# A change to a kernel

A Trainium2 kernel in raw Bass. Each change is traced through the code before it is run; then its result is given, and at the end why.

## The inputs

The reference program's inputs, by name, type and shape:

~~~text
x: float32 [96, 512]
src: int32 [1536]
dst: int32 [1536]
edge_type_2: int32 [1536]
edge_type_8: int32 [1536]
edge_weight: float32 [1536]
L0_gnn_Wq: float32 [512, 512]
L0_gnn_Wk: float32 [512, 512]
L0_gnn_Wv: float32 [512, 512]
L0_gnn_bq: float32 [512]
L0_gnn_bk: float32 [512]
L0_gnn_bv: float32 [512]
L1_gnn_basis1: float32 [30, 512, 512]
L1_gnn_att1: float32 [2, 30]
L1_gnn_gate_w1: float32 [2, 512, 1]
L1_gnn_root1: float32 [512, 512]
L1_gnn_bias1: float32 [512]
L1_gnn_basis2: float32 [30, 512, 512]
L1_gnn_att2: float32 [2, 30]
L1_gnn_gate_w2: float32 [2, 512, 1]
L1_gnn_root2: float32 [512, 512]
L1_gnn_bias2: float32 [512]
L2_gnn_W1: float32 [512, 1024]
L2_gnn_a_src1: float32 [4, 256]
L2_gnn_a_dst1: float32 [4, 256]
L2_gnn_b1: float32 [1024]
L2_gnn_W2: float32 [1024, 1024]
L2_gnn_a_src2: float32 [4, 256]
L2_gnn_a_dst2: float32 [4, 256]
L2_gnn_b2: float32 [1024]
L2_gnn_Wfc: float32 [1024, 512]
L2_gnn_bfc: float32 [512]
L3_gnn_basis0: float32 [4, 512, 512]
L3_gnn_comp0: float32 [8, 4]
L3_gnn_bias0: float32 [512]
L3_gnn_loop0: float32 [512, 512]
L3_gnn_basis1: float32 [4, 512, 512]
L3_gnn_comp1: float32 [8, 4]
L3_gnn_bias1: float32 [512]
L3_gnn_loop1: float32 [512, 512]
~~~

## The kernel

This version passes the check below. Parts that the changes do not touch are left out, as marked.

~~~python
from contextlib import ExitStack
import concourse.bass as bass
from concourse import mybir
F32 = mybir.dt.float32
BF16 = mybir.dt.bfloat16
I32 = mybir.dt.int32
ALU = mybir.AluOpType
ACT = mybir.ActivationFunctionType
X = mybir.AxisListType.X
N = 96
D = 512
E = 1536
P = 128
EC = E // P
KC = D // P
HEADS, HD = 8, 64
NB, NR = 30, 2
BLOCKS = 4
BP = NB * BLOCKS
GROUPS, STEPS = 4, 4
TILE = BLOCKS * GROUPS * STEPS
TILES = D // TILE
HALVES = 2
SLOTS = 8
LOOP_TILES = SLOTS // HALVES
GH, GC = 4, 256
GD = GH * GC
ET, EB = 8, 4
EPS = 1e-5
ABSENT = -1e30
ROW_BV, ROW_L1B, ROW_B1, ROW_B2, ROW_BFC, ROW_L3B = 0, 1, 3, 5, 7, 8
ROWS = 10
def gnn_blocks(nc, io, out):
    with ExitStack() as ctx:
        def sb(name, shape, dt=F32):
            return ctx.enter_context(nc.sbuf_tensor(name, shape, dt))
        def sem(name):
            return ctx.enter_context(nc.semaphore(name))
# ... lines 39 to 51 left out
        yT = sb("yT", [P, TILES, N])
        y_now = sb("y_now", [P, LOOP_TILES, N])
        w_sb = sb("w_sb", [P, 2, D])
        x = sb("x", [N, D])
# ... lines 56 to 64 left out
        bqk = sb("bqk", [1, 2, HD])
        gate_rows = sb("gate_rows", [2 * NR, D])
        gateT = sb("gateT", [P, KC, 2 * NR])
        edge_i = sb("edge_i", [P, 4, EC], I32)
        edge_f = sb("edge_f", [P, 4, EC])
        weight = sb("weight", [P, EC])
        comp = sb("comp", [P, 2, ET * EB])
        att_rows = sb("att_rows", [2 * NR, NB])
        att_p = sb("att_p", [BP, 2 * NR])
        same_block = sb("same_block", [BP, BLOCKS])
        att_w = sb("att_w", [BP, 2, 160])
        edge_area = sb("edge_area", [P, 3 * EC * N // 2])
        hots = edge_area[:].bitcast(BF16).rearrange("p (a e n) -> p a e n", a=3, e=EC)
        src_hot, dst_hot, src_hot0 = hots[:, 0], hots[:, 1], hots[:, 2]
        src_c = sb("src_c", [P, 2, N])
        mix3 = sb("mix3", [N, 2, 5 * N])
        is_rel0 = sb("is_rel0", [P, EC])
        has_edge = sb("has_edge", [N, N])
        relT = sb("relT", [N, NR, N])
        gat_count = sb("gat_count", [N, N])
        absent = sb("absent", [N, N])
        is_type = sb("is_type", [P, EC, ET])
        typed = sb("typed", [P, EC, EB, ET])
        coef = sb("coef", [P, EC, 2, EB])
        work = sb("work", [P, 2, 2 * EB * N])
        score = work[0:N, 0, 0:GH * N].rearrange("p (g s) -> p g s", g=GH)
        score2 = work[0:N, 0, GH * N:2 * GH * N].rearrange("p (g s) -> p g s", g=GH)
        alphaT = work[0:N, 1, 0:GH * N].rearrange("p (g s) -> p g s", g=GH)
        dot_out = [work[0:N, 1, GH * N:GH * N + GC], typed[0:N].rearrange("p e b t -> p (e b t)")[:, 0:GC]]
        expand = work[0:2 * NR, 1, GH * N + GC:GH * N + GC + BP].rearrange("p (b k) -> p b k", b=NB)
        avec_rows = work[0:LOOP_TILES].rearrange("p a f -> p (a f)")[:, 2 * N:16 * N].rearrange(
            "p (i f) -> p i f", i=2)[:, :, 0:D]
        al = sb("al", [N, 2, GH])
        stat = sb("stat", [N, 44])
        z_exp = sb("z_exp", [N, NR])
        gate = sb("gate", [N, NR])
        bank = [ctx.enter_context(nc.psum_tensor(f"bank{i}", [P, D], F32)) for i in range(8)]
        W1 = ring[:, 0, :].rearrange("p (k f) -> p k f", k=4)
        W2 = ring[:, 1:3, :].rearrange("p s (k f) -> p (s k) f", k=4)
        Wfc = ring[:, 3, :].rearrange("p (k f) -> p k f", k=8)
        conv_w = [[ring[:, slot, c * 4 * D:(c + 1) * 4 * D].rearrange("p (k f) -> p k f", k=KC) for slot, c in at]
                  for at in (((4, 0), (4, 1), (5, 0), (5, 1), (6, 0)), ((7, 0), (7, 1), (0, 0), (0, 1), (6, 1)))]
        names = """x_in edges_in rel_in wqk_in wv_in bias_in bqk_in rows_in avec_in gate_in att_in etype_in weight_in comp_in
            root1_in root2_in w1_in w1b_in w2_in w2b_in wfc_in b0a_in b0b_in loops_in b1a_in b1b_in out_done
            ident_ready iota_ready consts_ready edges_float hots_ready hot0_ready
            half_free w_copied y_ready contracted
            counts_done rel_ready edge_mask gat_mask
            ln_stats ln_var ln_rstd ln_centred h_ready hT_done hT_ready low_done low_ready high_done high_ready
            qk_done qk_ready v_done v_ready scores_done masked max_ready exp_ready att_norm att_turned att_turned_ready
            attn_done x_ready
            expand_ready attp_done attp_ready block_ready attw_zero attw_ready gateT_done gateT_ready
            gates_done z_ready gate_p1 gate_ready mixed_zero mixed_ready yT_done yT_a yT_ready agg_started
            coef_steps coef_ready hot_c_ready hot_w_ready hot_w_used mix_ready
            avec_done avec_ready
            bvec_done bvec_ready proj_done src_dots dst_dots diag_ready e_done softmax_step s_masked s_exp
            gat_h_ready alpha_ready gat_rcp alpha_turned alphaT_ready
            gat_out gat_low_ready gat_h2_ready gat_h3_ready
            fc_done zT_done zT_dve zT_act conv_done result_ready""".split()
        s = {n: sem(n) for n in names}
        half_in = [sem(f"half_in{i}") for i in range(SLOTS)]
        block = ctx.enter_context(nc.Block())
        def row(ap):
            return ap.rearrange("(a f) -> a f", a=1)
        def chunked(w):
            return w.rearrange("(k p) f -> p k f", p=P)
        BN, MEAN, VAR, VAR_EPS, RSTD, NEG_MAX, EXP_SUM, EXP_RCP, NEG_HALF = 32, 6, 7, 10, 11, 8, 9, 12, 16
        GAT_MAX, GAT_SUM, GAT_RCP = 20, 24, 28
        def pick(r, of=ROWS):
            return ident[0:of, r:r + 1].broadcast_to([of, N])
        def rstd_pow(pool, n):
            pool.wait_ge(s["consts_ready"], 1)
            pool.wait_ge(s["ln_var"], n)
            nc.gpsimd.tensor_tensor(stat[:, RSTD:RSTD + 1], stat[:, VAR_EPS:VAR_EPS + 1],
                                    stat[:, NEG_HALF:NEG_HALF + 1], ALU.pow).then_inc(s["ln_rstd"], 1)
        def copy_low(act, g):
            act.wait_ge(s["low_done"], g + 1)
            nc.scalar.copy(hT[:, 0:4, :], bank[3][:, 0:4 * N].rearrange("p (k n) -> p k n", k=4)
                           ).then_inc(s["low_ready"], 1)
        def evacuate(engine, head):
            to = gat_o[:, head * GC:(head + 1) * GC]
            ps = (bank[4], bank[4], bank[4], bank[5])[head][0:N, head % 2 * GC:(head % 2 + 1) * GC]
            scale = stat[:, GAT_RCP + head:GAT_RCP + head + 1]
            if engine is nc.scalar:
                return engine.activation(to, ps, ACT.Relu, scale=scale)
            return engine.tensor_scalar(to, ps, scale, 0.0, ALU.mult, ALU.max)
        def edge_coefficients(dve):
            dve.wait_ge(s["etype_in"], 16)
            dve.wait_ge(s["comp_in"], 32)
            dve.wait_ge(s["weight_in"], 16)
            nc.vector.tensor_copy(edge_f[:, 3, :], edge_i[:, 3, :]).then_inc(s["coef_steps"], 1)
            dve.wait_ge(s["coef_steps"], 1)
            nc.vector.tensor_tensor(is_type[:], edge_f[:, 3, :].unsqueeze(2).broadcast_to([P, EC, ET]),
                                    iota[:, 0:ET].unsqueeze(1).broadcast_to([P, EC, ET]), ALU.is_equal
                                    ).then_inc(s["coef_steps"], 1)
            dve.wait_ge(s["coef_steps"], 2)
            for layer in range(2):
                nc.vector.tensor_tensor(
                    typed[:], is_type[:].unsqueeze(2).broadcast_to([P, EC, EB, ET]),
                    comp[:, layer, :].rearrange("p (t b) -> p b t", t=ET).unsqueeze(1).broadcast_to([P, EC, EB, ET]),
                    ALU.mult).then_inc(s["coef_steps"], 1)
                dve.wait_ge(s["coef_steps"], 3 + 2 * layer)
                nc.vector.tensor_reduce(coef[:, :, layer, :], typed[:], X, ALU.add).then_inc(s["coef_steps"], 1)
                dve.wait_ge(s["coef_steps"], 4 + 2 * layer)
            both = coef[:].rearrange("p e l b -> p e (l b)")
            nc.vector.tensor_tensor(both, both, weight[:].unsqueeze(2).broadcast_to([P, EC, 2 * EB]), ALU.mult
                                    ).then_inc(s["coef_ready"], 1)
        def gat_softmax(dve, g, half):
            n = 2 * g + half + 1
            heads = slice(2 * half, 2 * half + 2)
            both = (2 * half, 2 * half + 1)
            sc, sc2 = score[:, heads, :], score2[:, heads, :]
            def step(ins, k):
                ins.then_inc(s["softmax_step"], 1)
                dve.wait_ge(s["softmax_step"], 2 * (n - 1) + k)
            def per_head(ap):
                return ap.unsqueeze(2).broadcast_to([N, 2, N])
            def every_head(ap):
                return ap.unsqueeze(1).broadcast_to([N, 2, N])
            def dots(side, done):
                for head in (2 * half, 2 * half + 1):
                    nc.vector.tensor_tensor_reduce(
                        out=dot_out[head % 2], in0=gat_bank(g, half)[0:N, head % 2 * GC:(head % 2 + 1) * GC],
                        in1=avec[:, 2 * g + side, head * GC:(head + 1) * GC], scale=1.0, scalar=0.0,
                        op0=ALU.mult, op1=ALU.add, accum_out=al[:, side, head:head + 1]).then_inc(s[done], 1)
            dve.wait_ge(s["avec_ready"], 8)
            dve.wait_ge(s["bvec_ready"], 4)
            dve.wait_ge(s["proj_done"], n)
            if n > 1:
                dve.wait_ge(s["dst_dots"], 2 * (n - 1))
            dots(0, "src_dots")
            dve.wait_ge(s["src_dots"], 2 * n)
            nc.vector.tensor_tensor(sc, every_head(ident[0:N, 0:N]), per_head(al[:, 0, heads]), ALU.mult
                                    ).then_inc(s["diag_ready"], 1)
            dots(1, "dst_dots")
            dve.wait_ge(s["dst_dots"], 2 * n)
            dve.wait_ge(s["e_done"], n)
            step(nc.vector.tensor_tensor(sc, bank[5][0:N, 2 * half * N:(2 * half + 2) * N].rearrange("p (g n) -> p g n", g=2),
                                         per_head(al[:, 1, heads]), ALU.add), 1)
            step(nc.vector.scalar_tensor_tensor(out=sc2, in0=sc, scalar=0.2, in1=sc, op0=ALU.mult, op1=ALU.max), 2)
            for m, head in enumerate(both):
                nc.vector.tensor_tensor_reduce(
                    out=score[:, head, :], in0=score2[:, head, :], in1=absent[:], scale=-1.0, scalar=-2 * ABSENT,
                    op0=ALU.add, op1=ALU.min, accum_out=stat[:, GAT_MAX + head:GAT_MAX + head + 1]
                    ).then_inc(s["s_masked"], 1)
            cols = slice(half * D, (half + 1) * D)
            nc.vector.tensor_tensor(gat_h[:, cols], gat_bank(g, half)[0:N, :], bvec[:, g, cols], ALU.add
                                    ).then_inc(s["gat_h_ready"], 1)
            for m, head in enumerate(both):
                dve.wait_ge(s["s_exp"], 2 * (n - 1) + m + 1)
                nc.vector.tensor_tensor_reduce(
                    out=score2[:, head, :], in0=score[:, head, :], in1=gat_count[:], scale=1.0, scalar=0.0,
                    op0=ALU.mult, op1=ALU.add, accum_out=stat[:, GAT_SUM + head:GAT_SUM + head + 1]
                    ).then_inc(s["alpha_ready"], 1)
            dve.wait_ge(s["alpha_ready"], 2 * n)
            nc.vector.reciprocal(stat[:, GAT_RCP + both[0]:GAT_RCP + both[0] + 2],
                                 stat[:, GAT_SUM + both[0]:GAT_SUM + both[0] + 2]).then_inc(s["gat_rcp"], 1)
        def gat_bank(g, half):
            return bank[((0, 1), (7, 2))[g][half]]
        def basis_product(pe, layer, it, u, half):
            slot = HALVES * u + half
            pe.wait_ge(half_in[slot], it * 16 + (layer * TILES // LOOP_TILES + 1) * 16)
            for step in range(STEPS // HALVES):
                q = half * (STEPS // HALVES) + step
                for j in range(GROUPS):
                    c = (j * (STEPS // HALVES) + step) * D
                    mm = nc.tensor.matmul(bank[u % 2][32 * j:32 * j + 32, :],
                                          att_w[:, layer, q * 32:(q + 1) * 32], ring[0:BP, slot, c:c + D],
                                          start=(q == 0), stop=(q == STEPS - 1))
            mm.then_inc(s["half_free"], 1)
        def contract(pe, layer, it, u):
            mm_tile = it * LOOP_TILES + (layer * TILES + u + 1)
            pe.wait_ge(s["w_copied"], mm_tile)
            pe.wait_ge(s["y_ready"], mm_tile)
            nc.tensor.matmul(bank[2][0:N, :], y_now[:, u, :], w_sb[:, u % 2, :], start=False, stop=True,
                             skip_group_check=True).then_inc(s["contracted"], 1)
        def open_edge_mixes(pe):
            pe.wait_ge(s["yT_ready"], 2)
            for n in range(2):
                nc.tensor.matmul(bank[6 + n][0:N, 0:EB * N], ident[0:1, 1:N + 1],
                                 ones[0:1, :].unsqueeze(1).broadcast_to([1, EB, N]), start=True, stop=True,
                                 skip_group_check=True)
        def edge_mix(pe, c, b):
            pe.wait_ge(s["hot_c_ready"], c + 1)
            pe.wait_ge(s["hot_w_ready"], c + 1)
            for n in range(2):
                mm = nc.tensor.matmul(bank[6 + n][0:N, 0:EB * N], src_c[:, b, :],
                                      work[:, b, n * EB * N:(n + 1) * EB * N], start=False, stop=True,
                                      skip_group_check=True)
            mm.then_inc(s["hot_w_used"], 1)
        def gat_vector(pe, it, u):
            nc.tensor.matmul(bank[3 + u % 2][0:N, :],
                             pick(u, LOOP_TILES), avec_rows[:, bass.ds(it, 1), :], start=True, stop=True).then_inc(s["avec_done"], 1)
        def bias_bank(g):
            return bank[(4, 3, 4, 5)[g]]
        def gat_biases(pe, gs):
            for g in gs:
                if g >= 2:
                    pe.wait_ge(s["bvec_ready"], g - 1)
                nc.tensor.matmul(bias_bank(g)[0:N, :], pick(ROW_B1 + g), rows[:], start=True, stop=True
                                 ).then_inc(s["bvec_done"], 1)
        def biases_out(act, gs):
            for g in gs:
                act.wait_ge(s["bvec_done"], g + 1)
                nc.scalar.copy(bvec[:, g // 2, (g % 2) * D:(g % 2 + 1) * D], bias_bank(g)[0:N, :]
                               ).then_inc(s["bvec_ready"], 1)
        def late_loads(sp):
            sp.dma_start(edge_i[:, 3, :], io["edge_type_8"].rearrange("(p c) -> p c", p=P)).then_inc(s["etype_in"], 16)
            sp.dma_start(weight[:], io["edge_weight"].rearrange("(p c) -> p c", p=P)).then_inc(s["weight_in"], 16)
            for layer in range(2):
                sp.dma_start(comp[:, layer, :], io[f"L3_gnn_comp{layer}"].rearrange("t b -> (t b)").partition_broadcast(P)
                              ).then_inc(s["comp_in"], 16)
            single = ((ROW_BFC, "L2_gnn_bfc"), (ROW_L3B, "L3_gnn_bias0"), (ROW_L3B + 1, "L3_gnn_bias1"))
            double = ((ROW_B1, io["L2_gnn_b1"]), (ROW_B2, io["L2_gnn_b2"]))
            for r, name in single:
                sp.dma_start(rows[r:r + 1, :], row(io[name])).then_inc(s["rows_in"], 16)
            for r, ap in double:
                sp.dma_start(rows[r:r + 2, :], ap.rearrange("(a f) -> a f", a=2)).then_inc(s["rows_in"], 16)
            sp.dma_start(root2, chunked(io["L1_gnn_root2"])).then_inc(s["root2_in"], 16)
        @block.sync
        def _(sp):
            sp.dma_start(x[:], io["x"]).then_inc(s["x_in"], 16)
            sp.dma_start(wqk[:, 0, :, :], chunked(io["L0_gnn_Wq"])[:, :, D - HD:D]).then_inc(s["wqk_in"], 16)
            sp.dma_start(wv, chunked(io["L0_gnn_Wv"])).then_inc(s["wv_in"], 16)
            sp.dma_start(wqk[:, 1, :, :], chunked(io["L0_gnn_Wk"])[:, :, D - HD:D]).then_inc(s["wqk_in"], 16)
            sp.dma_start(root1, chunked(io["L1_gnn_root1"])).then_inc(s["root1_in"], 16)
            for n, name in enumerate(("bq", "bk")):
                sp.dma_start(bqk[:, n, :], row(io[f"L0_gnn_{name}"])[:, D - HD:D]).then_inc(s["bqk_in"], 16)
            sp.dma_start(rows[ROW_BV:ROW_BV + 1, :], row(io["L0_gnn_bv"])).then_inc(s["bias_in"], 16)
            for r in range(2):
                sp.dma_start(rows[ROW_L1B + r:ROW_L1B + r + 1, :], row(io[f"L1_gnn_bias{r + 1}"])).then_inc(s["bias_in"], 16)
            for layer, basis in enumerate((io["L1_gnn_basis1"], io["L1_gnn_basis2"])):
                if layer:
                    late_loads(sp)
                view = basis.rearrange("b (t k j h q) o -> t h b k j (q o)", t=TILES, k=BLOCKS, j=GROUPS, h=HALVES)
                with sp.Fori(0, TILES // LOOP_TILES) as it:
                    for slot in range(SLOTS):
                        sp.wait_ge(s["half_free"], it * SLOTS + (layer * TILES * HALVES + slot + 1))
                        tile = view[bass.ds(it * LOOP_TILES + slot // HALVES, 1), slot % HALVES]
                        sp.dma_start(ring[0:BP, slot, :].rearrange("p (j f) -> p j f", j=GROUPS),
                                     tile.rearrange("t b k j f -> (t b) k j f")).then_inc(half_in[slot], 16)
            def slot_free(slot):
                sp.wait_ge(s["half_free"], 2 * TILES * HALVES + slot + 1)
            w1, w2 = chunked(io["L2_gnn_W1"]), chunked(io["L2_gnn_W2"])
# ... lines 308 to 316 left out
            def bases(to, basis, b):
                return sp.dma_start(to, basis[b:b + 2].rearrange("b (k p) f -> p (b k) f", p=P))
# ... lines 319 to 335 left out
        def _(pool):
            nc.gpsimd.memset(stat[0:1, 13:14], 0.0).then_inc(s["half_free"], SLOTS)
            nc.gpsimd.memset(stat[0:1, 14:15], 0.0).then_inc(s["contracted"], LOOP_TILES)
            nc.gpsimd.memset(stat[0:1, 15:16], 0.0).then_inc(s["hot_w_used"], 2)
            nc.gpsimd.iota(iota[:], [[1, N]], base=0, channel_multiplier=0,
                           allow_small_or_imprecise_dtypes=True).then_inc(s["iota_ready"], 1)
            nc.gpsimd.memset(ident[:], 0.0).then_inc(s["ident_ready"], 1)
            pool.wait_ge(s["ident_ready"], 1)
# ... lines 344 to 348 left out
            rstd_pow(pool, 1)
            nc.gpsimd.memset(mixed[:], 0.0).then_inc(s["mixed_zero"], 1)
            rstd_pow(pool, 2)
            pool.wait_ge(s["coef_ready"], 1)
            pool.wait_ge(s["avec_done"], 8)
            with pool.Fori(0, EC // 2) as it:
                for b in range(2):
                    pool.wait_ge(s["hot_w_used"], it * 2 + (b + 1))
                    nc.gpsimd.tensor_copy(src_c[:, b:b + 1, :], src_hot[:, bass.ds(it * 2 + b, 1), :]
                                          ).then_inc(s["hot_c_ready"], 1)
                    nc.gpsimd.tensor_tensor(
                        work[:, b, :].rearrange("p (c n) -> p c n", n=N),
                        dst_hot[:, bass.ds(it * 2 + b, 1), :].broadcast_to([P, 2 * EB, N]),
                        coef[:, bass.ds(it * 2 + b, 1), :, :].rearrange("p e l b -> p (e l b)").unsqueeze(2)
                        .broadcast_to([P, 2 * EB, N]),
                        ALU.mult).then_inc(s["hot_w_ready"], 1)
# ... lines 365 to 367 left out
        def _(act):
            for n, name in enumerate(("src", "dst")):
                act.dma_start(edge_i[:, n, :], io[name].rearrange("(p c) -> p c", p=P)).then_inc(s["edges_in"], 16)
            act.dma_start(edge_i[:, 2, :], io["edge_type_2"].rearrange("(p c) -> p c", p=P)).then_inc(s["rel_in"], 16)
            for layer in range(2):
                act.dma_start(att_rows[layer * NR:(layer + 1) * NR, :], io[f"L1_gnn_att{layer + 1}"]
                              ).then_inc(s["att_in"], 16)
                act.dma_start(gate_rows[layer * NR:(layer + 1) * NR, :],
                              io[f"L1_gnn_gate_w{layer + 1}"].rearrange("r f a -> r (f a)")).then_inc(s["gate_in"], 16)
            for n, name in enumerate(("a_src1", "a_dst1", "a_src2", "a_dst2")):
                act.dma_start(avec_rows[n % 2 * 2:n % 2 * 2 + 2, n // 2, :],
                              io[f"L2_gnn_{name}"].rearrange("g c -> (g c)").rearrange("(a f) -> a f", a=2)
                              ).then_inc(s["avec_in"], 16)
            act.wait_ge(s["qk_done"], 1)
            nc.scalar.copy(qk, bank[5][0:HD, 0:2 * N].rearrange("p (a n) -> p a n", a=2)).then_inc(s["qk_ready"], 1)
            act.wait_ge(s["v_done"], 1)
            nc.scalar.copy(v, bank[6][0:N, :]).then_inc(s["v_ready"], 1)
            act.wait_ge(s["max_ready"], 1)
            nc.scalar.activation(score[:, 1, :], score[:, 0, :], ACT.Exp, bias=stat[:, NEG_MAX:NEG_MAX + 1],
                                 accum_out=stat[:, EXP_SUM:EXP_SUM + 1]).then_inc(s["exp_ready"], 1)
            for layer in range(2):
                act.wait_ge(s["gates_done"], layer + 1)
                nc.scalar.activation(z_exp[:], bank[4][0:N, 0:NR], ACT.Exp, scale=-1.0).then_inc(s["z_ready"], 1)
                act.wait_ge(s["yT_done"], 2 * layer + 1)
                if layer:
                    act.wait_ge(s["y_ready"], TILES)
                nc.scalar.copy(yT[:, 0:4, :], bank[5][:, 0:4 * N].rearrange("p (t n) -> p t n", t=4)
                               ).then_inc(s["yT_a"], 1)
                if layer:
                    biases_out(act, range(0, 2))
                with act.Fori(0, TILES // LOOP_TILES) as it:
                    for u in range(LOOP_TILES):
                        act.wait_ge(s["half_free"], it * SLOTS + (SLOTS + HALVES * (layer * TILES + u + 1)))
                        nc.scalar.copy(w_sb[:, u % 2, :], bank[u % 2][:]).then_inc(s["w_copied"], 1)
                        if layer == 0:
                            act.wait_ge(s["avec_done"], it * LOOP_TILES + (u + 1))
                            nc.scalar.copy(early[0:N, :].rearrange("p (g f) -> p g f", g=8)
                                           [:, bass.ds(it * LOOP_TILES + u, 1), :],
                                           bank[3 + u % 2][0:N, :].unsqueeze(1)).then_inc(s["avec_ready"], 1)
            biases_out(act, range(2, 4))
            for g in range(2):
                for half in range(2):
                    n = 2 * g + half + 1
                    heads = slice(2 * half, 2 * half + 2)
                    if half:
                        copy_low(act, g)
                    for m, head in enumerate((2 * half, 2 * half + 1)):
                        act.wait_ge(s["s_masked"], 2 * (n - 1) + m + 1)
                        nc.scalar.activation(score[:, head, :], score[:, head, :], ACT.Exp, scale=-1.0,
                                             bias=stat[:, GAT_MAX + head:GAT_MAX + head + 1]).then_inc(s["s_exp"], 1)
                    act.wait_ge(s["alpha_turned"], n)
                    nc.scalar.copy(alphaT[:, heads, :],
                                   bank[6][0:N, 2 * half * N:(2 * half + 2) * N].rearrange("p (g n) -> p g n", g=2)
                                   ).then_inc(s["alphaT_ready"], 1)
                    act.wait_ge(s["gat_rcp"], n)
                    if half == 0:
                        act.wait_ge(s["gat_out"], 3 * g + 1)
                        for head in (0, 1):
                            evacuate(nc.scalar, head).then_inc(s["gat_low_ready"], 1)
                    else:
                        act.wait_ge(s["gat_out"], 3 * g + 3)
                        evacuate(nc.scalar, 3).then_inc(s["gat_h3_ready"], 1)
            for layer in range(2):
                for k in (1, 3):
                    act.wait_ge(s["zT_done"], layer * KC + k + 1)
                    nc.scalar.copy(zT[:, k, :], bank[3 + k][:, 0:5 * N]).then_inc(s["zT_act"], 1)
        @block.vector
        def _(dve):
            def norm_stats(part):
                nc.vector.bn_stats(stat[:, BN + 6 * part:BN + 6 * part + 6], x[:, part * GC:(part + 1) * GC]
                                   ).then_inc(s["ln_stats"], 1)
            def layer_norm(n):
                dve.wait_ge(s["ln_stats"], 3 * n - 1)
                nc.vector.bn_aggr(stat[:, MEAN:MEAN + 2], stat[:, BN:BN + 12]).then_inc(s["ln_stats"], 1)
                dve.wait_ge(s["ln_stats"], 3 * n)
                nc.vector.tensor_scalar(stat[:, VAR_EPS:VAR_EPS + 1], stat[:, VAR:VAR + 1], EPS, None, ALU.add
                                        ).then_inc(s["ln_var"], 1)
                nc.vector.tensor_scalar(h[:], x[:], stat[:, MEAN:MEAN + 1], 0.0, ALU.subtract, ALU.max
                                        ).then_inc(s["ln_centred"], 1)
                dve.wait_ge(s["ln_centred"], n)
                dve.wait_ge(s["ln_rstd"], n)
                nc.vector.tensor_scalar(h[:], h[:], stat[:, RSTD:RSTD + 1], None, ALU.mult).then_inc(s["h_ready"], 1)
            def copy_hT(n):
                dve.wait_ge(s["hT_done"], n)
                nc.vector.tensor_copy(hT[:, 0:4, :], bank[3][:, 0:4 * N].rearrange("p (k n) -> p k n", k=4)
                                      ).then_inc(s["hT_ready"], 1)
            dve.wait_ge(s["x_in"], 16)
            for part in range(2):
                norm_stats(part)
            layer_norm(1)
            dve.wait_ge(s["edges_in"], 32)
            nc.vector.tensor_copy(edge_f[:, 0:2, :], edge_i[:, 0:2, :]).then_inc(s["edges_float"], 1)
            dve.wait_ge(s["rel_in"], 16)
            nc.vector.tensor_copy(edge_f[:, 2, :], edge_i[:, 2, :]).then_inc(s["edges_float"], 1)
            dve.wait_ge(s["edges_float"], 2)
            nc.vector.tensor_scalar(is_rel0[:], edge_f[:, 2, :], 0.0, None, ALU.is_equal).then_inc(s["edges_float"], 1)
            dve.wait_ge(s["iota_ready"], 1)
            every_node = iota[:].unsqueeze(1).broadcast_to([P, EC, N])
            for n, hot in enumerate((src_hot, dst_hot)):
                nc.vector.tensor_tensor(hot, edge_f[:, n, :].unsqueeze(2).broadcast_to([P, EC, N]), every_node,
                                        ALU.is_equal).then_inc(s["hots_ready"], 1)
            dve.wait_ge(s["edges_float"], 3)
            dve.wait_ge(s["hots_ready"], 2)
            nc.vector.tensor_tensor(src_hot0, src_hot, is_rel0[:].unsqueeze(2).broadcast_to([P, EC, N]),
                                    ALU.mult).then_inc(s["hot0_ready"], 1)
            dve.wait_ge(s["ident_ready"], 2)
            nc.vector.tensor_reduce(same_block[:], ident[0:BP, 0:BP].rearrange("p (b k) -> p k b", k=BLOCKS), X, ALU.add
                                    ).then_inc(s["block_ready"], 1)
            nc.vector.memset(att_w[:], 0.0).then_inc(s["attw_zero"], 1)
            copy_hT(1)
# ... lines 478 to 495 left out
            dve.wait_ge(s["masked"], 1)
            nc.vector.tensor_reduce(stat[:, NEG_MAX:NEG_MAX + 1], score[:, 0, :], X, ALU.max, negate=True
                                    ).then_inc(s["max_ready"], 1)
            dve.wait_ge(s["exp_ready"], 1)
# ... lines 500 to 525 left out
            for layer in range(2):
                copy_hT(2 + layer)
                dve.wait_ge(s["z_ready"], layer + 1)
                nc.vector.tensor_scalar(gate[:], z_exp[:], 1.0, None, ALU.add).then_inc(s["gate_p1"], 1)
                dve.wait_ge(s["gate_p1"], layer + 1)
                nc.vector.reciprocal(gate[:], gate[:]).then_inc(s["gate_ready"], 1)
                dve.wait_ge(s["gate_ready"], layer + 1)
                dve.wait_ge(s["mixed_zero"], 1)
                for r in range(NR):
                    nc.vector.tensor_scalar(
                        mixed[:, r, :].rearrange("p (t s r k) -> p t s r k", t=TILES, r=NR, k=BLOCKS)[:, :, :, r, :],
                        h[:].rearrange("p (t k s) -> p t s k", t=TILES, k=BLOCKS),
                        gate[:, r:r + 1], None, ALU.mult).then_inc(s["mixed_ready"], 1)
                dve.wait_ge(s["yT_done"], 2 * layer + 2)
                nc.vector.tensor_copy(yT[:, 4:8, :], bank[6][:, 0:4 * N].rearrange("p (t n) -> p t n", t=4)
                                      ).then_inc(s["yT_ready"], 1)
                if layer:
                    edge_coefficients(dve)
                dve.wait_ge(s["yT_a"], layer + 1)
                dve.wait_ge(s["yT_ready"], layer + 1)
                with dve.Fori(0, TILES // LOOP_TILES) as it:
                    for u in range(LOOP_TILES):
                        dve.wait_ge(s["contracted"], it * LOOP_TILES + (layer * TILES + u + 1))
                        nc.vector.tensor_copy(y_now[:, u:u + 1, :], yT[:, bass.ds(it * LOOP_TILES + u, 1), :]
                                              ).then_inc(s["y_ready"], 1)
                dve.wait_ge(s["contracted"], LOOP_TILES + (layer + 1) * TILES)
                if layer == 0:
                    nc.vector.tensor_scalar(h[:], bank[2][0:N, :], 0.0, None, ALU.max).then_inc(s["h_ready"], 1)
# ... lines 554 to 559 left out
            for g in range(2):
# ... lines 561 to 566 left out
                for half in range(2):
                    gat_softmax(dve, g, half)
                dve.wait_ge(s["gat_rcp"], 2 * g + 2)
                dve.wait_ge(s["gat_out"], 3 * g + 2)
                evacuate(nc.vector, 2).then_inc(s["gat_h2_ready"], 1)
                dve.wait_ge(s["high_done"], g + 1)
                nc.vector.tensor_copy(hT[:, 4:8, :], bank[3][:, 0:4 * N].rearrange("p (k n) -> p k n", k=4)
# ... lines 574 to 595 left out
        def _(pe):
            def transposes(source, n, to, done):
                for k in range(4):
                    c = (n + k) * P
                    mm = nc.tensor.transpose(to[:, k * N:(k + 1) * N], source[:, c:c + P], ident[0:N, 0:N])
                mm.then_inc(s[done], 1)
# ... lines 602 to 608 left out
            for n in range(2):
                q_ps = bank[5][0:HD, n * N:(n + 1) * N]
                nc.tensor.matmul(q_ps, bqk[:, n, :], ones[0:1, :], start=True, stop=False)
                for k in range(KC):
                    mm = nc.tensor.matmul(q_ps, wqk[:, n, k, :], hT[:, k, :], start=False, stop=(k == KC - 1))
            mm.then_inc(s["qk_done"], 1)
            pe.wait_ge(s["hots_ready"], 2)
            pe.wait_ge(s["hot0_ready"], 1)
            for n, (left, right) in enumerate(((src_hot, dst_hot), (dst_hot, src_hot), (dst_hot, src_hot0))):
                for c in range(EC):
                    mm = nc.tensor.matmul(bank[4][0:N, n * N:(n + 1) * N], left[:, c, :], right[:, c, :],
                                          start=(c == 0), stop=(c == EC - 1))
            mm.then_inc(s["counts_done"], 1)
            pe.wait_ge(s["qk_ready"], 1)
            nc.tensor.matmul(bank[7][0:N, 0:N], qk[:, 0, :], qk[:, 1, :], start=True, stop=True).then_inc(s["scores_done"], 1)
            pe.wait_ge(s["bias_in"], 48)
            nc.tensor.matmul(bank[6][0:N, :], ones[0:1, :], rows[0:1, :], start=True, stop=False)
            pe.wait_ge(s["wv_in"], 16)
            for k in range(KC):
# ... lines 628 to 640 left out
            pe.wait_ge(s["att_turned_ready"], 1)
            nc.tensor.matmul(bank[5][0:N, 0:D - HD], uniform[:], v[:, 0:D - HD], start=True, stop=True)
            nc.tensor.matmul(bank[5][0:N, D - HD:D], alphaT[:, 0, :], v[:, D - HD:D], start=True, stop=True
                             ).then_inc(s["attn_done"], 1)
            for layer in range(2):
# ... lines 646 to 650 left out
                for k in range(KC):
                    mm = nc.tensor.matmul(bank[4][0:N, 0:NR], hT[:, k, :], gateT[:, k, layer * NR:(layer + 1) * NR],
                                          start=(k == 0), stop=(k == KC - 1))
                mm.then_inc(s["gates_done"], 1)
                pe.wait_ge(s["bias_in"], 48)
                nc.tensor.matmul(bank[2][0:N, :], pick(ROW_L1B + layer, ROW_B1), rows[0:ROW_B1, :], start=True, stop=True,
                                 skip_group_check=True)
                pe.wait_ge(s[f"root{layer + 1}_in"], 16)
                root = (root1, root2)[layer]
                for k in range(KC):
                    nc.tensor.matmul(bank[2][0:N, :], hT[:, k, :], root[:, k, :], start=False, stop=True,
                                     skip_group_check=True)
                pe.wait_ge(s["mixed_ready"], 2 * (layer + 1))
                pe.wait_ge(s["rel_ready"], 2)
                for t in range(TILES):
# ... lines 666 to 669 left out
                    if t % 4 == 3:
                        mm.then_inc(s["yT_done"], 1)
                pe.wait_ge(s["attw_ready"], 4)
                if layer == 0:
                    pe.wait_ge(s["avec_in"], 64)
                else:
                    pe.wait_ge(s["rows_in"], 16 * 5)
                    gat_biases(pe, range(0, 2))
                    open_edge_mixes(pe)
                rounds = TILES // LOOP_TILES
                mixes = ((0,), (1, 2), (3,), (4,))
                with pe.Fori(0, rounds) as it:
                    for u in range(LOOP_TILES):
                        basis_product(pe, layer, it, u, 0)
                        if u:
                            contract(pe, layer, it, u - 1)
                        if layer == 0:
                            gat_vector(pe, it, u)
                        else:
                            for n in mixes[u]:
                                edge_mix(pe, it * (EC // rounds) + n, n % 2)
                        basis_product(pe, layer, it, u, 1)
                    contract(pe, layer, it, LOOP_TILES - 1)
                    if layer:
                        edge_mix(pe, it * (EC // rounds) + EC // rounds - 1, 1)
                if layer == 0:
                    pe.wait_ge(s["avec_ready"], 8)
            def keep_clock(n, b):
                for _ in range(n):
                    nc.tensor.matmul(bank[b][0:N, :], src_hot[:, 0, :], hots[:, 1].rearrange("p e n -> p (e n)")[:, 0:D],
                                     start=True, stop=True)
            def proj(g, half, k):
                last = (3, 7)[g]
                mm = nc.tensor.matmul(gat_bank(g, half)[0:N, :], hT[:, k, :], (W1, W2)[g][:, k, half * D:(half + 1) * D],
                                      start=(k == 0), stop=(k == last))
                if k == last:
                    mm.then_inc(s["proj_done"], 1)
            def fc(part, k):
                cols = slice(part * GC, (part + 1) * GC)
                mm = nc.tensor.matmul(bank[part][0:N, 0:GC], hT[:, k, :], Wfc[:, k, cols], start=False, stop=(k == 7))
                if k == 7:
                    mm.then_inc(s["fc_done"], 1)
            def turn_low(g):
                pe.wait_ge(s["gat_low_ready"], 2 * (g + 1))
                transposes(gat_o, 0, bank[3], "low_done")
            def turn_high(g):
                pe.wait_ge(s["gat_h2_ready"], g + 1)
                pe.wait_ge(s["gat_h3_ready"], g + 1)
                transposes(gat_o, 4, bank[3], "high_done")
            def source_scores(g, half):
                n = 2 * g + half + 1
                pe.wait_ge(s["diag_ready"], n)
                nc.tensor.matmul(bank[5][0:N, 2 * half * N:(2 * half + 2) * N], ones[:],
                                 score[:, 2 * half:2 * half + 2, :].rearrange("p g n -> p (g n)"),
                                 start=True, stop=True).then_inc(s["e_done"], 1)
            def turn_weights(g, half):
                for head in (2 * half, 2 * half + 1):
                    pe.wait_ge(s["alpha_ready"], 4 * g + head + 1)
                    mm = nc.tensor.transpose(bank[6][0:N, head * N:(head + 1) * N], score2[:, head, :], ident[0:N, 0:N])
                mm.then_inc(s["alpha_turned"], 1)
            def weigh(g, half):
                pe.wait_ge(s["alphaT_ready"], 2 * g + half + 1)
                pe.wait_ge(s["gat_h_ready"], 2 * g + half + 1)
                if half:
                    pe.wait_ge(s["gat_low_ready"], 2 * (g + 1))
                for head in (2 * half, 2 * half + 1):
                    ps = (bank[4], bank[4], bank[4], bank[5])[head]
                    mm = nc.tensor.matmul(ps[0:N, head % 2 * GC:(head % 2 + 1) * GC], alphaT[:, head, :],
                                          gat_h[:, head * GC:(head + 1) * GC], start=True, stop=True)
                    if head:
                        mm.then_inc(s["gat_out"], 1)
            gat_biases(pe, range(2, 4))
            pe.wait_ge(s["h_ready"], 4)
# ... lines 743 to 787 left out
            for part in range(2):
                nc.tensor.matmul(bank[part][0:N, 0:GC], pick(ROW_BFC), rows[:, part * GC:(part + 1) * GC],
                                 start=True, stop=False)
            source_scores(1, 1)
            pe.wait_ge(s["low_ready"], 2)
# ... lines 793 to 806 left out
            for layer in range(2):
                parts = (((bank[7], slice(0, D)),), ((bank[2], slice(0, GC)), (bank[1], slice(GC, D))))[layer]
                for ps, cols in parts:
                    nc.tensor.matmul(ps[0:N, 0:D // len(parts)], pick(ROW_L3B + layer), rows[:, cols],
                                     start=True, stop=False)
                if layer == 0:
                    keep_clock(8, 2)
                pe.wait_ge(s["h_ready"], 5 + layer)
                pe.wait_ge(s["mix_ready"], 4)
                for k in range(KC):
                    nc.tensor.matmul(bank[3 + k][:, 0:5 * N], h[:, k * P:(k + 1) * P], mix3[:, layer, :],
                                     start=True, stop=True).then_inc(s["zT_done"], 1)
                for name in (("b0a_in", "b0b_in"), ("b1a_in", "b1b_in"))[layer]:
                    pe.wait_ge(s[name], 16)
                pe.wait_ge(s["loops_in"], 32)
                for part, (ps, cols) in enumerate(parts):
                    for k in range(KC):
                        pe.wait_ge(s[("zT_dve", "zT_act")[k % 2]], 2 * layer + k // 2 + 1)
# ... lines 825 to 829 left out
_OUTS = [((N, D), "float32")]
def kernel(**inputs):
# ... lines 832 to 837 left out
    for name in inputs:
        a = _np.ascontiguousarray(inputs[name])
        arrays[f"in_{name}_dram"] = a
        io[name] = nc.dram_tensor(f"in_{name}_dram", a.shape, _mybir.dt.from_np(a.dtype), kind="ExternalInput").ap()
    shape, dtype = _OUTS[0]
    result = nc.dram_tensor("out_0_dram", shape, _mybir.dt.from_np(_np.dtype(dtype)), kind="ExternalOutput").ap()
# ... lines 844 to 847 left out
~~~

## The check

Each version is built for the chip and then run in the instruction-level simulator with its race detector on. The run must end, and the outputs must be finite and agree with the reference within bounds. A version can fail by a data race, a semaphore race, a deadlock, NaN or inf, wrong values, a read of memory that it has not written, or a refusal by the build. The simulator fills memory that was never written with NaN and refuses most reads of bytes that still belong to an earlier tile.

## Change 1, to the kernel above

~~~diff
--- before.py
+++ after.py
@@ -113,7 +113,7 @@
             qk_done qk_ready v_done v_ready scores_done masked max_ready exp_ready att_norm att_turned att_turned_ready
             attn_done x_ready
             expand_ready attp_done attp_ready block_ready attw_zero attw_ready gateT_done gateT_ready
-            gates_done z_ready gate_p1 gate_ready mixed_zero mixed_ready yT_done yT_a yT_ready agg_started
+            gates_done z_ready gate_p1 gate_ready mixed_zero mixed_ready yT_done yT_a yT_ready
             coef_steps coef_ready hot_c_ready hot_w_ready hot_w_used mix_ready
             avec_done avec_ready
             bvec_done bvec_ready proj_done src_dots dst_dots diag_ready e_done softmax_step s_masked s_exp
@@ -181,13 +181,19 @@
             def every_head(ap):
                 return ap.unsqueeze(1).broadcast_to([N, 2, N])
             def dots(side, done):
-                for head in (2 * half, 2 * half + 1):
+                for head in both:
                     nc.vector.tensor_tensor_reduce(
                         out=dot_out[head % 2], in0=gat_bank(g, half)[0:N, head % 2 * GC:(head % 2 + 1) * GC],
                         in1=avec[:, 2 * g + side, head * GC:(head + 1) * GC], scale=1.0, scalar=0.0,
                         op0=ALU.mult, op1=ALU.add, accum_out=al[:, side, head:head + 1]).then_inc(s[done], 1)
+            def head_1_out():
+                dve.wait_ge(s["gat_rcp"], 2 * g + 1)
+                dve.wait_ge(s["gat_out"], 3 * g + 1)
+                evacuate(nc.vector, 1).then_inc(s["gat_low_ready"], 1)
             dve.wait_ge(s["avec_ready"], 8)
             dve.wait_ge(s["bvec_ready"], 4)
+            if half and g:
+                head_1_out()
             dve.wait_ge(s["proj_done"], n)
             if n > 1:
                 dve.wait_ge(s["dst_dots"], 2 * (n - 1))
@@ -196,12 +202,14 @@
             nc.vector.tensor_tensor(sc, every_head(ident[0:N, 0:N]), per_head(al[:, 0, heads]), ALU.mult
                                     ).then_inc(s["diag_ready"], 1)
             dots(1, "dst_dots")
+            if half and g == 0:
+                head_1_out()
             dve.wait_ge(s["dst_dots"], 2 * n)
             dve.wait_ge(s["e_done"], n)
             step(nc.vector.tensor_tensor(sc, bank[5][0:N, 2 * half * N:(2 * half + 2) * N].rearrange("p (g n) -> p g n", g=2),
                                          per_head(al[:, 1, heads]), ALU.add), 1)
             step(nc.vector.scalar_tensor_tensor(out=sc2, in0=sc, scalar=0.2, in1=sc, op0=ALU.mult, op1=ALU.max), 2)
-            for m, head in enumerate(both):
+            for head in both:
                 nc.vector.tensor_tensor_reduce(
                     out=score[:, head, :], in0=score2[:, head, :], in1=absent[:], scale=-1.0, scalar=-2 * ABSENT,
                     op0=ALU.add, op1=ALU.min, accum_out=stat[:, GAT_MAX + head:GAT_MAX + head + 1]
@@ -252,8 +260,8 @@
                                       skip_group_check=True)
             mm.then_inc(s["hot_w_used"], 1)
         def gat_vector(pe, it, u):
-            nc.tensor.matmul(bank[3 + u % 2][0:N, :],
-                             pick(u, LOOP_TILES), avec_rows[:, bass.ds(it, 1), :], start=True, stop=True).then_inc(s["avec_done"], 1)
+            nc.tensor.matmul(bank[3 + u % 2][0:N, :], pick(u, LOOP_TILES), avec_rows[:, bass.ds(it, 1), :],
+                             start=True, stop=True).then_inc(s["avec_done"], 1)
         def bias_bank(g):
             return bank[(4, 3, 4, 5)[g]]
         def gat_biases(pe, gs):
@@ -422,8 +430,7 @@
                     act.wait_ge(s["gat_rcp"], n)
                     if half == 0:
                         act.wait_ge(s["gat_out"], 3 * g + 1)
-                        for head in (0, 1):
-                            evacuate(nc.scalar, head).then_inc(s["gat_low_ready"], 1)
+                        evacuate(nc.scalar, 0).then_inc(s["gat_low_ready"], 1)
                     else:
                         act.wait_ge(s["gat_out"], 3 * g + 3)
                         evacuate(nc.scalar, 3).then_inc(s["gat_h3_ready"], 1)
~~~

### Trace

1. The diff, in order.
- Names: `agg_started` leaves the semaphore list.
- `dots`: `(2 * half, 2 * half + 1)` becomes `both`.
- New `head_1_out()` on VectorE: waits `gat_rcp` and `gat_out`, reads bank 4 columns 256:512 and `stat` column 29, writes `gat_o[:, 256:512]`, increments `gat_low_ready`.
- It is called before the `proj_done` wait for g=1, half=1, and after `dots(1, ...)` for g=0, half=1.
- The masking loop loses its unused `m`.
- `gat_vector`: line breaks only.
- ScalarE: `for head in (0, 1)` becomes head 0 only, with one `gat_low_ready` increment.

2. Names. No printed line uses `s["agg_started"]`; some lines are left out, so a use there cannot be excluded. `both` is assigned at the top of `gat_softmax`, before `dots` is defined, with the same two values. The masking loop never used `m`; the `s_exp` loop further down does, and it keeps its own `enumerate(both)`.

3. Operands of the new instruction. `evacuate(nc.vector, 1)` takes the `tensor_scalar` branch: `to = gat_o[:, 256:512]`, `ps = bank[4][0:N, 256:512]`, `scale = stat[:, 29:30]`, ops mult then max with 0.0. VectorE may read fp32 PSUM, and only one tensor input is in PSUM. ScalarE computed Relu(scale*x); max(x*scale, 0) is the same value. Legal and equivalent.

4. Is the scale ready? For half 0, `reciprocal` writes `stat[:, 28:30]` and increments `gat_rcp`, once per half. `head_1_out` waits for 2g+1: 1 for g=0, 3 for g=1. Those are the increments of (0,0) and (1,0), so the read follows the write by a semaphore on the same engine, which the Trainium skill's VectorE page requires because DRAIN alone does not protect such a read. The half-1 reciprocal writes columns 30:32 only. The g=1 overwrite of column 29 comes after `proj_done` 3, which lies behind PE's wait on `gat_low_ready` 2 through `turn_low(0)`, so the g=0 read has finished.

5. Is the PSUM data ready? `weigh` increments `gat_out` only `if head`: once in half 0, twice in half 1. For g=0 the values are 1, 2, 3; for g=1 they are 4, 5, 6. The wait for 3g+1 is 1 or 4, the completion of head 1. Heads 0 and 1 both sit in bank 4, and PE matmuls complete in order, so both are written.

6. Overwrites of bank 4. `weigh(g, 1)` puts head 2 into bank 4 columns 0:256 after `pe.wait_ge(s["gat_low_ready"], 2 * (g + 1))`. That count now needs one ScalarE increment and one VectorE increment. Could ScalarE alone supply two? Its second increment waits for `gat_out` 4, which comes from `weigh(1, 0)`. With g=0 finished first on PE, that matmul is behind the wait for 2. Could VectorE supply two? Its g=1 increment also waits for `gat_out` 4. The value is exactly 2 after g=0 and 4 after g=1, whichever engine comes first, and no wait uses an odd value. No wait can be met by the wrong increments.

7. Overwrites of `gat_o`. `turn_low(0)` reads columns 0:512 of `gat_o`. The g=1 write of 256:512 waits for `gat_out` 4, produced by PE after `turn_low(0)`, since the g=1 projection needs `hT` from it. The transposes complete earlier in PE order. This also holds on the new engine.

8. Deadlock for g=0. VectorE, half 1: waits `proj_done` 2, runs the source dots, increments `diag_ready` to 2, runs the destination dots, then waits `gat_out` 1. `weigh(0, 0)` needs `alphaT_ready` 1 and `gat_h_ready` 1. Both come from the half-0 work: `gat_h_ready`, `alpha_ready` and `gat_rcp` are issued before half 1 starts, and ScalarE's first `alphaT` copy precedes `copy_low(0)`. If PE issues `source_scores(0, 1)` ahead of `weigh(0, 0)`, `diag_ready` 2 is already on its way. Only a placement of `turn_low(0)` ahead of `proj(0, 1)` could lock; those PE lines are left out.

9. Deadlock for g=1. Here the call stands before `proj_done` 4 and before `diag_ready` 4. Does PE ask for `diag_ready` 4 before it produces `gat_out` 4? The printed tail is `source_scores(1, 1)` followed directly by `pe.wait_ge(s["low_ready"], 2)`. `low_ready` 2 comes from `copy_low(act, 1)`, which needs `low_done` 2, hence `turn_low(1)`, hence `weigh(1, 0)`. Nothing stands between the two lines, so both must be issued before `source_scores(1, 1)`. PE then sits at `gat_low_ready` 4 in `turn_low(1)`, and VectorE supplies it before its dots. Had the call stayed after `dots(1)`, as in g=0, that would be a cycle: PE at `turn_low(1)` would precede `source_scores(1, 1)`, though `diag_ready` itself would still come. The early placement needs only `gat_rcp` 3 and `gat_out` 4, and neither depends on half 1.

10. ScalarE side. After its head-0 evacuation it enters `copy_low(act, g)` and waits `low_done`, which now needs VectorE. VectorE needs from ScalarE only `alphaT_ready` 2g+1 (through PE), and that is earlier in ScalarE's queue. No cycle.

11. Bank sharing of readers. ScalarE reads bank 4 columns 0:256 (head 0) after `gat_rcp` 2g+1 and `gat_out` 3g+1. VectorE reads bank 4 columns 256:512 (head 1) after the same two values. Nothing orders the two. For g=1 both may start on the same increment. The PSUM page of the Trainium skill says two engines on one bank and quadrant collide on hardware, reads against reads included. As bytes the two reads are disjoint and change nothing, so results in a simulator would be unaffected. Whether its race detector counts a read beside a read as a bank conflict is not stated. The printed layout puts head 3 in bank 5 while VectorE reads head 2 from bank 4; PE writing head 3 at that time explains that by itself, so it proves no rule about readers.

12. Neighbours on VectorE. Before the g=1 call stand the half-0 reciprocal and its predecessors; none touches `gat_o` 256:512. After the g=0 call the next instruction waits `dst_dots` 4 and `e_done` 2 and works on bank 5 and `score`. `dot_out[1]` is in `typed` and `dot_out[0]` is in `work`; neither is read by the evacuation.

13. Weighing. Values, counts, overwrites and the printed waits close. The riskiest new access is VectorE's read of bank 4 beside ScalarE's: its data are ordered by `dve.wait_ge(s["gat_out"], 3 * g + 1)` and its reuse by PE's wait for `gat_low_ready` 2(g+1). What remains open is an unordered read-read pair in one bank, a real hazard on the chip, and a small deadlock risk in the left-out PE order. The forecast leans to a pass, with a bank conflict as the main alternative.

Verdict before the run: it passes the check (chance of passing: 60 in 100).

### Result

The version failed with a data race.

~~~text
PsumBankConflict: PSUM bank conflict (core 0): Activation READ(bank4) and the earlier DVE READ(bank4) both use PSUM bank 4, partitions 0-31, and nothing orders them: the earlier instruction is DVE instruction #118 and engine Activation is only synchronized with DVE instructions through #108.
Prior Instruction I-801 : DVE TensorScalarPtr wait:S[gat_out]>=1 out=[dt.float32@mixed_set+1280:[[2048, 96], [1, 256]]] in=[dt.float32@bank4_set+256:[[512, 96], [1, 256]], dt.float32@stat_set+29:[[44, 96], [1, 1]], 0] op0=AluOpType.mult reverse0=False op1=AluOpType.max reverse1=False apply_transpose=False is_tensor_scalar_addr=False is_scalar_tensor_tensor=False is_tensor_tensor_scan=False negate_second_output=False  update:S[gat_low_ready]++1
Current Instruction I-479 : ACT Activation wait:S[gat_out]>=1 out=[dt.float32@mixed_set+1024:[[2048, 96], [1, 256]]] in=[dt.float32@bank4_set:[[512, 96], [1, 256]], 0, dt.float32@stat_set+28:[[44, 96], [1, 1]], 0] func=ActivationFunctionType.Relu  update:S[gat_low_ready]++1
~~~

## Trying a fix

Step 11 found this: I-801 is VectorE's head 1, I-479 ScalarE's head 0, both released by `gat_out` in bank 4. `head_1_out` must wait for ScalarE's `gat_low_ready` increment, 2g+1; that adds no wait to ScalarE and covers both values of g.

~~~diff
--- before.py
+++ after.py
@@ -190,4 +190,5 @@
                 dve.wait_ge(s["gat_rcp"], 2 * g + 1)
                 dve.wait_ge(s["gat_out"], 3 * g + 1)
+                dve.wait_ge(s["gat_low_ready"], 2 * g + 1)
                 evacuate(nc.vector, 1).then_inc(s["gat_low_ready"], 1)
             dve.wait_ge(s["avec_ready"], 8)
~~~

ScalarE's head 0 now finishes before VectorE reads bank 4. Counts 1 and 3 can come only from ScalarE: VectorE's own increment follows its wait, and ScalarE's second needs `gat_out` 4, behind PE's wait for 2. ScalarE's evacuation needs only half-0 work, which VectorE issued earlier, so no cycle appears. The left-out PE order and an unseen later conflict are the remaining risks; a pass is likely. Chance of passing: 88 in 100.

The patched version passed the check.

The run confirms the order: ScalarE's head-0 read now ends before VectorE's head-1 read, for g=0 and g=1, and the added wait closes no cycle. The patched version was not run on a chip. The patch cures the fault. VectorE still evacuates head 1, so the change keeps its aim; what it gives up is any overlap of the two reads, which was the fault itself.

## Why change 1 failed

The deciding rule is on the PSUM page of the Trainium skill: two engines may not use one bank and quadrant unordered, reads against reads included, and disjoint columns do not help. A common wait on PE orders neither reader against the other. Before the change `for head in (0, 1):` put both reads on ScalarE's one queue.

A chip can be harmed: the page measures a ScalarE read with a VectorE read as raising `PSUM_COLLISION` and mostly returning wrong data when they overlap in time. Whether they overlap here was not run.

The trace in hindsight. Step 11 found the pair and the rule, then left open whether the race detector counts a read beside a read. The check's text names a data race without mentioning bank conflicts, but the result reports this one as such. Step 13 called the pair a real hazard on the chip and still leaned to a pass.

The message reports the g=0 pair; the g=1 pair was equally unordered in the printed code.

Step 12 says that none of the predecessors of the g=1 call touches `gat_o` 256:512. VectorE's own g=0 call wrote those columns. The read in `turn_low(0)` lies between the two writes, as step 7 argues, so the slip did not affect the result.

Step 9 contradicts itself: it calls a later placement a cycle and then says `diag_ready` would still come. A cycle would need `proj_done` 4 to lie behind `turn_low(1)`, and that order is not printed. The patched version keeps the early call for g=1, so its run does not test the point. The pass does rule out the deadlocks that steps 8 and 13 left open for the placements used.

To carry over. When part of a PSUM evacuation moves to another engine, list every access to that bank and quadrant, reads and writes alike, and require a semaphore path between any two that are on different engines. A shared wait on the PE producer orders neither reader against the other, and disjoint columns do not excuse them.
